# A change to a kernel

A Trainium2 kernel in Tile. Each change is traced through the code before it is run; then its result is given, and at the end why.

## The inputs

From the reference program:

~~~python
kernel_name = 'mk_adaln_ffn_d1_seqx_r2_033c92'
~~~

The reference program's inputs, by name, type and shape:

~~~text
x: float32 [32, 128, 2048]
condB_codebook: float32 [32]
L0_cond_weight: float32 [2048, 2048]
L0_cond_scale_log: float32 [2048, 16, 1]
L0_cond_lora_A: float32 [64, 2048]
L0_cond_lora_B: float32 [2048, 64]
L0_ffn_W_base: float32 [2048, 2048]
L0_ffn_b_base: float32 [2048]
L0_ffn_A_w: float32 [16, 2048]
L0_ffn_B_w: float32 [2048, 16]
L0_ffn_router_w: float32 [8, 2048]
L0_ffn_cores: float32 [8, 16, 16]
~~~

## The kernel

This version passes the check below.

~~~python
from contextlib import ExitStack
import concourse.bass as bass
import concourse.tile as tile
from concourse import mybir
from concourse.bass import ts
from concourse.masks import make_identity
from concourse._compat import with_exitstack
F32 = mybir.dt.float32
BF16 = mybir.dt.bfloat16
U16 = mybir.dt.uint16
I32 = mybir.dt.int32
AF = mybir.ActivationFunctionType
ALU = mybir.AluOpType
AX = mybir.AxisListType
PSUM = bass.MemoryType.PSUM
DRAM = bass.MemoryType.DRAM
P = 128
BIG = 3.0e38
LORA_SCALE = 32.0 / 64.0
MIX_SCALE = 32.0 / 16.0
def quantizer_tables(nc, work, const, psum, cb):
    K = cb.shape[1]
    T = K - 1
    levels = K.bit_length() - 1
    assert K == 1 << levels
    top = work.tile([P, 1], F32, name="top")
    nc.vector.tensor_reduce(top, cb, AX.X, ALU.max, apply_absolute_value=True)
    nc.vector.tensor_scalar(top, top, 1e-8, None, ALU.max)
    rtop = work.tile([P, 1], F32, name="rtop")
    nc.vector.reciprocal(rtop, top)
    nc.vector.tensor_scalar(cb, cb, rtop, None, ALU.mult)
    t = work.tile([P, T], F32, name="t")
    nc.vector.tensor_tensor(t, cb[:, 0:T], cb[:, 1:K], ALU.add)
    nc.vector.tensor_scalar(t, t, 0.5, None, ALU.mult)
    lo = work.tile([P, 1], F32, name="lo0")
    hi = work.tile([P, 1], F32, name="hi0")
    nc.vector.memset(lo, -BIG)
    nc.vector.memset(hi, BIG)
    for d in range(levels):
        n = 1 << d
        first, apart = (K >> (d + 1)) - 1, K >> d
        node = t[:, first : first + (n - 1) * apart + 1 : apart]
        lo2 = work.tile([P, n, 2], F32, name=f"lo{d + 1}")
        hi2 = work.tile([P, n, 2], F32, name=f"hi{d + 1}")
        nc.vector.tensor_copy(lo2[:, :, 0], lo)
        nc.vector.tensor_tensor(lo2[:, :, 1], lo, node, ALU.max)
        nc.vector.tensor_tensor(hi2[:, :, 0], hi, node, ALU.min)
        nc.vector.tensor_copy(hi2[:, :, 1], hi)
        lo, hi = (a.rearrange("p n c -> p (n c)") for a in (lo2, hi2))
    before = work.tile([P, T, T], F32, name="before")
    nc.gpsimd.memset(before, 0.0)
    for m in range(1, T):
        nc.gpsimd.memset(before[:, m, 0:m], 1.0)
    place = work.tile([P, T], F32, name="place")
    nc.vector.tensor_reduce(place, before, AX.X, ALU.add)
    def inner(a, n):
        return a.unsqueeze(1).to_broadcast([P, n, a.shape[1]])
    def outer(a, n):
        return a.unsqueeze(2).to_broadcast([P, a.shape[1], n])
    less = work.tile([P, T, T], F32, name="less")
    nc.vector.tensor_tensor(less, inner(t, T), outer(t, T), ALU.is_equal)
    nc.vector.tensor_tensor(before, before, less, ALU.mult)
    nc.vector.tensor_tensor(less, inner(t, T), outer(t, T), ALU.is_lt)
    nc.vector.tensor_tensor(less, less, before, ALU.add)
    rank = work.tile([P, T], F32, name="rank")
    nc.vector.tensor_reduce(rank, less, AX.X, ALU.add)
    nc.vector.tensor_tensor(less, inner(rank, T), outer(place, T), ALU.is_equal)
    nc.vector.tensor_tensor(less, less, inner(t, T), ALU.mult)
    tsort = work.tile([P, T], F32, name="tsort")
    nc.vector.tensor_reduce(tsort, less, AX.X, ALU.add)
    leaf = work.tile([P, T, K], F32, name="leaf")
    below = work.tile([P, T, K], F32, name="below")
    nc.vector.tensor_tensor(leaf, outer(tsort, K), inner(lo, T), ALU.is_ge)
    nc.vector.tensor_tensor(below, outer(tsort, K), inner(hi, T), ALU.is_lt)
    nc.vector.tensor_tensor(leaf, leaf, below, ALU.mult)
    nc.vector.tensor_tensor(leaf, leaf, inner(cb, T), ALU.mult)
    step = psum.tile([P, T], F32, name="step")
    nc.vector.tensor_reduce(step, leaf, AX.X, ALU.add)
    neg_t = const.tile([P, T], F32, name="neg_t")
    nc.vector.tensor_scalar(neg_t, tsort, -1.0, 0.0, ALU.mult, ALU.add)
    return neg_t, step
def exp_exact(nc, work, out, x):
    shape = list(x.shape)
    v = nc.vector
    v.tensor_scalar(x, x, -87.0, 88.0, ALU.max, ALU.min)
    k = work.tile(shape, F32, name="exp_k")
    half = 1.5 * 2.0**23
    v.tensor_scalar(k, x, 1.44269504088896341, half, ALU.mult, ALU.add)
    v.tensor_scalar(k, k, half, None, ALU.subtract)
    r = work.tile(shape, F32, name="exp_r")
    v.scalar_tensor_tensor(r, k, -0.693359375, x, ALU.mult, ALU.add)
    v.scalar_tensor_tensor(r, k, 2.12194440e-4, r, ALU.mult, ALU.add)
    y = work.tile(shape, F32, name="exp_y")
    v.tensor_scalar(y, r, 1.9875691500e-4, None, ALU.mult)
    for c in (1.3981999507e-3, 8.3334519073e-3, 4.1665795894e-2, 1.6666665459e-1, 5.0000001201e-1):
        v.scalar_tensor_tensor(y, y, c, r, ALU.add, ALU.mult)
    v.tensor_tensor(y, y, r, ALU.mult)
    v.tensor_tensor(y, y, r, ALU.add)
    bits = work.tile(shape, I32, name="exp_bits")
    v.tensor_scalar(bits, k, 127.0, float(1 << 23), ALU.add, ALU.mult)
    v.scalar_tensor_tensor(out, y, 1.0, bits.bitcast(F32), ALU.add, ALU.mult)
@with_exitstack
def adaln_ffn_kernel(
    ctx: ExitStack,
    tc: tile.TileContext,
    xT: bass.AP,
    codebook: bass.AP,
    weight: bass.AP,
    scale_log: bass.AP,
    lora_A: bass.AP,
    lora_B: bass.AP,
    lora_BT: bass.AP,
    wbT: bass.AP,
    bias: bass.AP,
    raT: bass.AP,
    bwT: bass.AP,
    cores: bass.AP,
    outT: bass.AP,
):
    nc = tc.nc
    D, N = xT.shape
    NS, _, NM, _ = weight.shape
    NB = wbT.shape[0]
    OQ = wbT.shape[3]
    O = NB * OQ
    BC = OQ // 4
    NOB = O // P
    NI = D // P
    R = lora_A.shape[0]
    NRA = raT.shape[2]
    Q = bwT.shape[0]
    E = NRA - Q
    K = codebook.shape[0]
    T = K - 1
    F = NM * P
    RP = 32
    TG = 1024
    HT = TG // 2
    QT = TG // 4
    NG = N // TG
    NSUB = TG // P
    OUTER = [1, 5, 6, 2, 3, 7, 4]
    INNER = [1, 6, 2, 5, 7, 3, 4]
    slot = {m: i for i, m in enumerate(OUTER)}
    place = {m: i for i, m in enumerate((1, 2, 4, 5, 6, 3, 7))}
    NK = NS // 4
    HB = NK * 2
    strip = [j * NK + k for k in range(NK) for j in range(4)]
    const = ctx.enter_context(tc.tile_pool(name="const", bufs=1))
    dram = ctx.enter_context(tc.tile_pool(name="dram", bufs=1, space=DRAM))
    rac = const.tile([P, NS, RP], F32, name="rac")
    nc.gpsimd.memset(rac, 0.0)
    cb = const.tile([P, K], F32, name="cb")
    ident = const.tile([P, P], F32, name="ident")
    ones = const.tile([P, 1], F32, name="ones")
    accs = [const.tile([P, HT], F32, name=f"accs_{h}") for h in range(2)]
    cores_sb = const.tile([P, 4, RP], F32, name="cores_sb")
    bw_sb = const.tile([P, NOB // 4, P], F32, name="bw_sb")
    def constants():
        make_identity(nc, ident)
        nc.gpsimd.memset(cores_sb, 0.0)
        nc.gpsimd.tensor_copy(ones, ident[:, Q : Q + 1])
        for j in range(1, 4):
            nc.gpsimd.tensor_tensor(ones, ones, ident[:, RP * j + Q : RP * j + Q + 1], ALU.add)
        for j in range(4):
            nc.sync.dma_start(cores_sb[:, j, 0:Q], cores)
            for rows, what in ((slice(RP * j, RP * j + Q), bwT), (slice(RP * j + Q, RP * j + Q + 1), bias)):
                nc.sync.dma_start(bw_sb[rows], what.rearrange("q (n j p) -> q j n p", j=4, p=P)[:, j])
    wc_dram = [dram.tile([P, 4, NB, 4, BC], F32, name=f"wc_dram{g}") for g in range(NK)]
    s_dram = dram.tile([7, 7, P, NK, OQ], F32, name="s_dram")
    UP = {1: 0, 2: 1, 7: 2, 4: 3}
    MORE = {5: 0, 6: 1, 3: 2}
    PAIRS = [(1, 2), (7, 4), (5, 6), (3,)]
    cols = {}
    def columns(g, b, up, more):
        cols[g, b] = {
            "up": up.rearrange("p (j b a c) -> p j b a c", j=4, b=2, a=2),
            "more": more.rearrange("p (j b a c) -> p j b a c", j=3, b=2, a=2),
        }
    def fetch(g, b):
        for j in range(4):
            ih, col = j // 2, j % 2
            nc.sync.dma_start(
                cols[g, b]["up"][:, ih::2, col],
                wc_dram[g][:, j, b].rearrange("p (h a) c -> p h a c", a=2),
            )
    def outer_w(v, g, b):
        up, more = cols[g, b]["up"], cols[g, b]["more"]
        def t(out, in0, in1, op):
            out, in0, in1 = (x.rearrange("p b a c -> p (b a c)") for x in (out, in0, in1))
            v.tensor_tensor(out, in0, in1, op)
        t(more[:, 0], up[:, 2], up[:, 3], ALU.add)
        t(more[:, 1], more[:, 0], up[:, 0], ALU.subtract)
        t(up[:, 2], up[:, 0], up[:, 2], ALU.subtract)
        t(more[:, 2], up[:, 1], more[:, 1], ALU.subtract)
    def inner_w(v, z, w11, w21, w12, w22):
        v.tensor_tensor(z[:, :, 0], w21, w22, ALU.add)
        v.tensor_tensor(z[:, :, 1], z[:, :, 0], w11, ALU.subtract)
        v.tensor_tensor(z[:, :, 3], w11, w21, ALU.subtract)
        v.tensor_tensor(z[:, :, 2], w12, z[:, :, 1], ALU.subtract)
    def some(g, b, ms):
        which, at = ("up", UP) if ms[0] in UP else ("more", MORE)
        return cols[g, b][which][:, at[ms[0]] : at[ms[0]] + len(ms)]
    def inner_some(v, g, b, ms, z):
        z = z.rearrange("p (o m c) -> p o m c", o=2, m=4)
        y = some(g, b, ms)
        inner_w(v, z[:, 0 : len(ms)], *(y[:, :, c, a] for c in range(2) for a in range(2)))
        cols[g, b][ms] = z
    def put(g, b, ms, q=nc.sync):
        c = ts(b, BC)
        y, z = some(g, b, ms), cols[g, b][ms]
        step = slot[ms[-1]] - slot[ms[0]] or 1
        to = s_dram[slot[ms[0]] : slot[ms[-1]] + 1 : step].rearrange("k m p g o -> p k m g o")
        for n in range(len(ms)):
            q.dma_start(to[:, n, 1:3, g, c], y[:, n, 1])
            q.dma_start(to[:, n, 3:7, g, c], z[:, n])
        q.dma_start(to[:, :, 0, g, c], y[:, :, 0, 0])
    with ExitStack() as sa:
        sa.enter_context(tc.manual_schedule())
        lap = sa.enter_context(tc.tile_pool(name="lap", bufs=4))
        big = sa.enter_context(tc.tile_pool(name="big", bufs=1))
        wcp = sa.enter_context(tc.tile_pool(name="wcp", bufs=3))
        wpool = sa.enter_context(tc.tile_pool(name="wpool", bufs=2))
        psum_t = sa.enter_context(tc.tile_pool(name="psum_t", bufs=1, space=PSUM))
        psum_d = sa.enter_context(tc.tile_pool(name="psum_d", bufs=1, space=PSUM))
        psum_m = sa.enter_context(tc.tile_pool(name="psum_m", bufs=3, space=PSUM))
        psum_a = sa.enter_context(tc.tile_pool(name="psum_a", bufs=2, space=PSUM))
        acc = [psum_a.tile([P, HT], F32, tag="acc", name=f"acc_{h}") for h in range(2)]
        ca = sa.enter_context(tc.tile_pool(name="ca", bufs=1))
        scale = ca.tile([P, NS, NM], F32, name="scale")
        rscale = ca.tile([P, NS, NM], F32, name="rscale")
        lora_BT_sb = ca.tile([2 * R, 2, 4, P], F32, name="lora_BT_sb")
        zp = sa.enter_context(tc.tile_pool(name="zp", bufs=2))
        strips = {}
        def load_w(i):
            w = wpool.tile([P, NM, P], F32, tag="w", name=f"w_{i}")
            nc.sync.dma_start(w, weight[strip[i]])
            strips.setdefault(i, {})["w"] = w
        def load_la(i):
            la = lap.tile([2 * R, P], F32, tag="la", name=f"la_{i}")
            for h in range(2):
                nc.sync.dma_start(la[h * R : h * R + R], lora_A[:, ts(strip[i], P)])
            strips.setdefault(i, {})["la"] = la
        with tc.tile_pool(name="tables", bufs=1) as tables:
            log = tables.tile([P, NS * NM], F32, name="log")
            nc.scalar.dma_start(log, scale_log.rearrange("p s m -> p (s m)"))
            for h in range(2):
                nc.scalar.dma_start(
                    lora_BT_sb[h * R : h * R + R], lora_BT.rearrange("r (f h n p) -> r h f n p", h=2, n=4, p=P)[:, h]
                )
            nc.sync.dma_start(cb, codebook.partition_broadcast(P))
            load_w(0)
            for i in range(3):
                load_la(i)
            load_w(1)
            exp_exact(nc, tables, scale.rearrange("p s m -> p (s m)"), log)
            nc.vector.reciprocal(rscale, scale)
            neg_t, step = quantizer_tables(nc, tables, const, psum_t, cb)
        mpool = sa.enter_context(tc.tile_pool(name="mpool", bufs=2))
        ypool = sa.enter_context(tc.tile_pool(name="ypool", bufs=1))
        apool = sa.enter_context(tc.tile_pool(name="apool", bufs=3))
        spool = sa.enter_context(tc.tile_pool(name="spool", bufs=2))
        xsp = sa.enter_context(tc.tile_pool(name="xsp", bufs=4))
        cl = sa.enter_context(tc.tile_pool(name="cl", bufs=1))
        lora_B_sb = zp.tile([P, NM, R], F32, tag="z", name="lora_B_sb")
        nc.sync.dma_start(lora_B_sb, lora_B.rearrange("(m p) r -> p m r", p=P))
        NST = NB // 2
        wb = []
        for b in range(NST):
            t = big.tile([P, NM, OQ], F32, name=f"wb_{b}")
            for h in range(2):
                m = ts(h, NM // 2)
                (nc.sync if h == 0 else nc.scalar).dma_start(t[:, m, :], wbT[b][:, m, :])
            wb.append(t)
        ra_sb = cl.tile([P, NM, NRA], F32, name="ra_sb")
        nc.sync.dma_start(ra_sb, raT)
        NC = 4
        CM = NM // NC
        stream = [(b, c) for c in range(NC) for b in range(NST, NB)]
        stream += [(b, c) for b in range(NST, NB) for c in range(NC)] * NS
        pieces = []
        def load_piece(q=nc.sync):
            if len(pieces) < len(stream):
                b, c = stream[len(pieces)]
                t = wcp.tile([P, CM, OQ], F32, tag="wbp", name=f"wbp_{len(pieces)}")
                q.dma_start(t, wbT[b][:, ts(c, CM), :])
                pieces.append(t)
        for _ in range(3):
            load_piece()
        taken = iter(range(len(stream)))
        def delta(i, f):
            d = psum_d.tile([P, NM // 2, P], F32, tag="d", name=f"d_{i}_{f}")
            for n in range(4):
                for h in range(2):
                    rows = slice(h * R, h * R + R)
                    nc.tensor.matmul(
                        d[:, 4 * h + n, :], lora_BT_sb[rows, f, n, :], strips[i]["la"][rows],
                        start=True, stop=True,
                    )
            strips[i]["d"] = d
        def half(i, f, t):
            return strips[i][t][:, ts(f, NM // 2), :]
        def new_a(i):
            strips[i]["a"] = apool.tile([P, NM, P], F32, tag="a", name=f"a_{i}")
        def scaled(i, f):
            if f == 0:
                new_a(i)
            nc.scalar.mul(half(i, f, "a"), strips[i]["d"], LORA_SCALE)
        def normalize(i, f):
            w = half(i, f, "w")
            if i == 0:
                nc.vector.scalar_tensor_tensor(w, strips[i]["d"], LORA_SCALE, w, ALU.mult, ALU.add)
            else:
                nc.gpsimd.tensor_tensor(w, w, half(i, f, "a"), ALU.add)
            r = rscale[:, strip[i], ts(f, NM // 2)]
            nc.gpsimd.tensor_tensor(w, w, r.unsqueeze(2).to_broadcast([P, NM // 2, P]), ALU.mult)
        def first_level(i):
            a = strips[i]["a"]
            nc.gpsimd.tensor_copy(a.rearrange("p m i -> p (m i)"), cb[:, 0:1].to_broadcast([P, F]))
        def quantize(i, at):
            q = strips[i]["w"].rearrange("p m i -> p (m i)")
            a = strips[i]["a"].rearrange("p m i -> p (m i)")
            for r in range(T):
                above = mpool.tile([P, F], BF16, tag="above", name=f"above_{i}_{r}")
                nc.scalar.activation(above, q, AF.Relu, bias=neg_t[:, r : r + 1])
                nc.vector.copy_predicated(
                    a, above.bitcast(U16), step[:, r : r + 1].to_broadcast([P, F])
                )
                for do in at.get(r, []):
                    do()
        def straight_through(i):
            for h in range(2):
                m = ts(h, NM // 2)
                w, a = strips[i]["w"][:, m, :], strips[i]["a"][:, m, :]
                sc = scale[:, strip[i], m].unsqueeze(2).to_broadcast([P, NM // 2, P])
                v = nc.vector if i == NS - 1 and h == 0 else nc.gpsimd
                v.tensor_tensor(a, a, w, ALU.subtract)
                v.tensor_tensor(a, a, w, ALU.add)
                v.tensor_tensor(a, a, sc, ALU.mult)
        lora_c = cl.tile([2 * R, NB // 2, OQ], F32, name="lora_c")
        lora_r = cl.tile([R, NRA], F32, name="lora_r")
        def lora_columns(pair):
            ps = psum_m.tile([P, OQ], F32, tag="m", name=f"lc_{pair}")
            for c in range(NC):
                bs = (2 * pair, 2 * pair + 1)
                t = [wb[b][:, ts(c, CM), :] if b < NST else pieces[next(taken)] for b in bs]
                for m in range(CM):
                    for h in range(2):
                        nc.tensor.matmul(
                            ps[h * R : h * R + R],
                            lora_B_sb[:, CM * c + m, :],
                            t[h][:, m, :],
                            start=c == 0 and m == 0,
                            stop=c == NC - 1 and m == CM - 1,
                            tile_position=(0, h * R),
                            skip_group_check=True,
                        )
                if bs[1] >= NST:
                    load_piece()
                    load_piece()
            nc.scalar.mul(lora_c[:, pair, :], ps, LORA_SCALE)
        def lora_router():
            ps = psum_m.tile([P, OQ], F32, tag="m", name="lc_r")
            for m in range(NM):
                nc.tensor.matmul(
                    ps[:R, :NRA], lora_B_sb[:, m, :], ra_sb[:, m, :], start=(m == 0), stop=(m == NM - 1)
                )
            nc.scalar.mul(lora_r, ps[:R, :NRA], LORA_SCALE)
        def low_rank(i, b, ps):
            rows = slice(b % 2 * R, b % 2 * R + R)
            nc.tensor.matmul(ps, strips[i]["la"][rows], lora_c[rows, b // 2, :], start=False, stop=True)
        def multiply(i, b, c):
            if c == 0:
                strips[i][b] = psum_m.tile([P, OQ], F32, tag="m", name=f"m_{i}_{b}")
            ps = strips[i][b]
            t = wb[b][:, ts(c, CM), :] if b < NST else pieces[next(taken)]
            for m in range(CM):
                nc.tensor.matmul(
                    ps, strips[i]["a"][:, CM * c + m, :], t[:, m, :], start=c == 0 and m == 0, stop=False
                )
            if c == NC - 1:
                low_rank(i, b, ps)
            if b >= NST:
                load_piece(nc.scalar if i == NS - 1 else nc.sync)
        def multiply_router(i):
            ps = psum_m.tile([P, OQ], F32, tag="m", name=f"m_{i}_r")
            for m in range(NM):
                nc.tensor.matmul(
                    ps[:, :NRA], strips[i]["a"][:, m, :], ra_sb[:, m, :], start=(m == 0), stop=False
                )
            nc.tensor.matmul(ps[:, :NRA], strips[i]["la"][:R], lora_r, start=False, stop=True)
            strips[i]["r"] = ps
        def keep(i, b):
            out = spool.tile([P, 4, BC], F32, tag="out", name=f"out_{i}_{b}")
            nc.scalar.copy(out.rearrange("p q c -> p (q c)"), strips[i][b])
            (nc.scalar if i == NS - 1 else nc.sync).dma_start(wc_dram[i // 4][:, i % 4, b], out)
        def keep_router(i):
            nc.scalar.copy(rac[:, strip[i], 0:NRA], strips[i]["r"][:, :NRA])
        def load_route(i):
            strips[i]["x"] = []
            for n in range(4):
                x = xsp.tile([P, 2 * HT], F32, tag="xs", name=f"xs_{i}_{n}")
                nc.sync.dma_start(x, xT[ts(strip[i], P), ts(n, 2 * HT)])
                strips[i]["x"].append(x)
        def route(i):
            for n in range(8):
                j = n % 4
                nc.tensor.matmul(
                    acc[n // 4][RP * j : RP * j + RP],
                    rac[:, strip[i], :],
                    strips[i]["x"][n // 2][:, ts(n % 2, HT)],
                    start=i == 0,
                    stop=i == NS - 1,
                    tile_position=(0, RP * j),
                    skip_group_check=True,
                )
        first = {}
        def first_fetch(h):
            g = NK - 1
            t = ypool.tile([P, 2048], F32, tag="up", name=f"first_{h}")
            z = ypool.tile([P, 1536], F32, tag="more", name=f"first_z_{h}")
            first[h] = (
                t[:, 0:1024].rearrange("p (b a k c) -> p b a k c", b=2, a=2, k=2),
                z[:, 0:1024].rearrange("p (o m c) -> p o m c", o=1, m=4),
            )
            for col in range(2):
                for a in range(2):
                    nc.sync.dma_start(first[h][0][:, col, a], wc_dram[g][:, col, ts(h, 2), a])
        def first_make(h):
            y, z = first[h]
            y = y.rearrange("p b a k c -> p b a (k c)")
            inner_w(nc.gpsimd, z, *(y[:, c : c + 1, a] for c in range(2) for a in range(2)))
        def first_put(h):
            y, z = first[h]
            y = y.rearrange("p b a k c -> p b a (k c)")
            c = ts(h, 2 * BC)
            to = s_dram[slot[1]].rearrange("m p g o -> p m g o")
            nc.sync.dma_start(to[:, 0, NK - 1, c], y[:, 0, 0])
            nc.sync.dma_start(to[:, 1:3, NK - 1, c], y[:, 1])
            nc.sync.dma_start(to[:, 3:7, NK - 1, c], z[:, 0])
        made = {5: [(0, 0)], 6: [(0, 1)], 7: [(0, 2)], 8: [(0, 3)], 9: [(1, 0)], 10: [(1, 1)],
                11: [(1, 2)], 12: [(1, 3)], 13: [(2, 0), (2, 1)], 14: [(2, 2), (2, 3)]}
        new_a(0)
        first_level(0)
        for f in range(2):
            delta(0, f)
            normalize(0, f)
        constants()
        for i in range(NS):
            at = {}
            def behind(r, f, *args):
                at.setdefault(r, []).append(lambda: f(*args))
            if i > 1:
                route(i - 2)
            if i + 1 < NS:
                delta(i + 1, 0)
                if i > 0:
                    behind(3, load_w, i + 1)
                behind(4, scaled, i + 1, 0)
                behind(8, normalize, i + 1, 0)
                behind(21, scaled, i + 1, 1)
                behind(23, normalize, i + 1, 1)
                behind(26, first_level, i + 1)
            if i > 1:
                behind(1, keep, i - 2, 1)
                behind(1, keep, i - 2, 3)
            if i > 0:
                behind(9, load_route, i - 1)
                for c in range(NC):
                    for b in (2, 0):
                        behind(2 + 3 * c, multiply, i - 1, b, c)
                behind(13, multiply_router, i - 1)
                if i + 1 < NS:
                    behind(13, delta, i + 1, 1)
                behind(16, keep, i - 1, 0)
                behind(17, keep, i - 1, 2)
                for c in range(NC):
                    for b in (3, 1):
                        behind((17, 19, 22, 25)[c], multiply, i - 1, b, c)
                behind(18, keep_router, i - 1)
                if i + 2 < NS:
                    behind(20, load_la, i + 2)
            else:
                behind(13, delta, i + 1, 1)
                behind(24, lora_columns, 0)
                behind(26, lora_columns, 1)
                behind(28, lora_router)
            for n, (g, b) in enumerate(made.get(i, [])):
                step_of = (10, 11, 14, 15, 17, 19, 22) if len(made[i]) == 1 else (
                    (4, 5, 8, 9, 10, 12, 14) if n == 0 else (17, 18, 21, 22, 24, 26, 29)
                )
                def begin(g, b):
                    columns(
                        g, b,
                        ypool.tile([P, 2048], F32, tag="up", name=f"up_{g}_{b}"),
                        ypool.tile([P, 1536], F32, tag="more", name=f"more_{g}_{b}"),
                    )
                    fetch(g, b)
                def inner_pair(g, b, ms):
                    z = zp.tile([P, 1024], F32, tag="z", name=f"z_{g}_{b}_{ms[0]}")
                    inner_some(nc.gpsimd, g, b, ms, z)
                behind(3 if len(made[i]) == 1 else 15 * n + 1, begin, g, b)
                r = step_of
                behind(r[0], outer_w, nc.gpsimd, g, b)
                behind(r[1], inner_pair, g, b, PAIRS[0])
                behind(r[1], inner_pair, g, b, PAIRS[1])
                behind(r[2], put, g, b, PAIRS[0])
                behind(r[3], put, g, b, PAIRS[1])
                behind(r[4], inner_pair, g, b, PAIRS[2])
                behind(r[4], inner_pair, g, b, PAIRS[3])
                behind(r[5], put, g, b, PAIRS[2])
                behind(r[6], put, g, b, PAIRS[3])
            if i == NS - 1:
                for h in range(2):
                    behind(9 * h + 2, first_fetch, h)
                    behind(9 * h + 6, first_make, h)
                    behind(9 * h + 9, first_put, h)
            quantize(i, at)
            straight_through(i)
        last = NS - 1
        route(last - 1)
        load_route(last)
        keep(last - 1, 1)
        keep(last - 1, 3)
        for bs in ((2, 0), (3, 1)):
            for c in range(NC):
                for b in bs:
                    multiply(last, b, c)
            if bs[0] == 2:
                multiply_router(last)
            for b in reversed(bs):
                keep(last, b)
            if bs[0] == 2:
                keep_router(last)
        route(last)
        for h in range(2):
            nc.scalar.copy(accs[h], acc[h])
    ctx.enter_context(tc.manual_schedule())
    def pool(name, bufs=1, **kwargs):
        return ctx.enter_context(tc.tile_pool(name=name, bufs=bufs, reuse_waits="tile", **kwargs))
    xpA = pool("xpA")
    mpU = pool("mpU")
    xp = pool("xp")
    tp = pool("tp")
    xrp = pool("xrp", 2)
    stp = pool("stp", 3)
    mp5 = pool("mp5")
    cp = pool("cp", 3)
    mpC = pool("mpC")
    mp1 = pool("mp1")
    up = pool("up")
    rp = pool("rp")
    ps_z = pool("ps_z", 3, space=PSUM)
    ps_m = pool("ps_m", 2, space=PSUM)
    home = {"M1": mp1, "M5": mp5, "U2": mpU, "C12": mpC}
    xTr = xT.rearrange("(c p) t -> p c t", p=P)
    outr = outT.rearrange("(c p) t -> p c t", p=P)
    state = {}
    live = {}
    def load_x(tag, g, ih, th):
        x = (xpA if tag == "xA" else xp).tile([P, HB, HT], F32, tag=tag, name=f"{tag}_{g}_{ih}{th}")
        for h in range(2):
            c = ts(h, HB // 2)
            nc.sync.dma_start(x[:, c], xTr[:, ts(2 * ih + h, HB // 2), ts(2 * g + th, HT)])
        live[tag] = x
    def load_s(n):
        k, m = OUTER[n // 7 % 7], INNER[n % 7]
        s = stp.tile([P, NK, OQ], F32, tag="s", name=f"s_{n}")
        nc.sync.dma_start(s, s_dram[slot[k], place[m]])
        state["s", n] = s
    def blk(x, a, b):
        return x[:, a * NK : (a + 1) * NK, b * QT : (b + 1) * QT]
    def outer(out, in0, in1, piece):
        c = ts(piece, HB // 4)
        nc.vector.tensor_tensor(live[out][:, c], live[in0][:, c], live[in1][:, c], ALU.subtract)
    OPERAND = {1: "xA", 5: "xB", 6: "xC", 2: "xA", 3: "xB", 7: "xA", 4: "xC"}
    def inner(n, t):
        x = live[OPERAND[OUTER[n % 7]]]
        out = tp.tile([P, NK, QT], F32, tag=f"t{t}", name=f"t{t}_{n}")
        state["t", n, t] = out
        in0, in1 = {
            1: lambda: (blk(x, 0, 1), blk(x, 0, 0)),
            2: lambda: (blk(x, 1, 1), state["t", n, 1]),
            3: lambda: (blk(x, 1, 1), blk(x, 0, 1)),
            4: lambda: (state["t", n, 2], blk(x, 1, 0)),
        }[t]()
        nc.vector.tensor_tensor(out, in0, in1, ALU.subtract)
    def product(n):
        o, m = n // 7, INNER[n % 7]
        x = live[OPERAND[OUTER[o % 7]]]
        rhs = {1: (0, 0), 2: (1, 0), 3: (1, 1)}.get(m)
        rhs = blk(x, *rhs) if rhs else state["t", o, {4: 4, 5: 1, 6: 2, 7: 3}[m]]
        s = state["s", n]
        more = m in (2, 3)
        key = {1: "a", 2: "a", 6: "b", 5: "c", 3: "c", 7: "d", 4: "e"}[m]
        if not more:
            state["z", o, key] = ps_z.tile([P, NK, QT], F32, tag="z", name=f"z_{n}")
        z = state["z", o, key]
        per = 512 // QT
        for c in range(NK):
            for k in range(NK):
                nc.tensor.matmul(
                    z[:, c, :],
                    s[:, k, ts(c, P)],
                    rhs[:, k, :],
                    start=not more and k == 0 and c % per == 0,
                    stop=k == NK - 1 and c % per == per - 1,
                    skip_group_check=True,
                )
    def bufs(g):
        return {t: state.get((t, g)) for t in ("M1", "M5", "U2", "C12")}
    def new(t, g):
        state[t, g] = home[t].tile([P, HB, HT], F32, tag=t, name=f"{t}_{g}")
        return state[t, g]
    def temp(t, o):
        state[t, o] = up.tile([P, NK, QT], F32, tag=t, name=f"{t}_{o}")
        return state[t, o]
    def block(g, o, a, b, ps, how):
        kind = OUTER[o % 7]
        add = ALU.subtract if kind == 4 else ALU.add
        t = {1: "M1", 5: "M5", 6: "U2", 2: "M1", 3: "C12", 7: "U2", 4: "U2"}[kind]
        dst = blk(state[t, g], a, b)
        if kind in (1, 5):
            nc.scalar.copy(dst, ps) if how is None else how(dst)
        elif kind == 6:
            m1 = blk(state["M1", g], a, b)
            if how is None:
                nc.vector.tensor_tensor(dst, ps, m1, ALU.add)
            else:
                how(dst)
                nc.gpsimd.tensor_tensor(dst, dst, m1, ALU.add)
        elif how is None:
            nc.vector.tensor_tensor(dst, dst, ps, add)
        else:
            c = cp.tile([P, NK, QT], F32, tag="c", name=f"c_{o}_{a}{b}")
            how(c)
            nc.gpsimd.tensor_tensor(dst, dst, c, add)
    def after(n):
        o, m = n // 7, INNER[n % 7]
        g = o // 7
        z = {k: state.get(("z", o, k)) for k in "abcde"}
        if m == 1:
            if OUTER[o % 7] in (1, 5, 6):
                new({1: "M1", 5: "M5", 6: "U2"}[OUTER[o % 7]], g)
            nc.scalar.copy(temp("m1", o), z["a"])
        elif m == 6:
            nc.vector.tensor_tensor(temp("u2", o), z["b"], state["m1", o], ALU.add)
        elif m == 2:
            block(g, o, 0, 0, z["a"], None)
        elif m == 5:
            nc.scalar.copy(temp("m5", o), z["c"])
        elif m == 7:
            nc.vector.tensor_tensor(temp("u3", o), z["d"], state["u2", o], ALU.add)
            block(
                g, o, 1, 1, None,
                lambda d: nc.gpsimd.tensor_tensor(d, state["u3", o], state["m5", o], ALU.add),
            )
        elif m == 3:
            block(
                g, o, 0, 1, None,
                lambda d: nc.vector.tensor_tensor(d, z["c"], state["u2", o], ALU.add),
            )
        elif m == 4:
            block(
                g, o, 1, 0, None,
                lambda d: nc.vector.tensor_tensor(d, state["u3", o], z["e"], ALU.subtract),
            )
    def join(t, g, parts):
        u = state["U2", g]
        m5 = state["M5", g]
        out = new("C12", g) if t == "C12" else m5
        for a in range(2):
            for b in range(2):
                nc.gpsimd.tensor_tensor(blk(out, a, b), blk(u, a, b), blk(m5, a, b), ALU.add)
    def logits(g):
        ps = ps_m.tile([P, 4, P], F32, tag="m", name=f"ra_{g}")
        for n in range(4):
            nc.tensor.matmul(ps[:, n], accs[g // 2][:, ts(n, P)], ident, start=True, stop=True)
        state["ra", g] = ps
    def softmax(g):
        ra = rp.tile([P, NSUB, NRA], F32, tag="ra", name=f"ra_sb_{g}")
        for h in range(2):
            c = RP * (2 * (g % 2) + h)
            nc.vector.tensor_copy(ra[:, 4 * h : 4 * h + 4, :], state["ra", g][:, :, c : c + NRA])
        lg = ra[:, :, Q:NRA]
        stat = rp.tile([P, NSUB], F32, tag="stat", name=f"stat_{g}")
        nc.vector.tensor_reduce(stat, lg, AX.X, ALU.max)
        e = rp.tile([P, NSUB, E], F32, tag="e", name=f"e_{g}")
        nc.vector.tensor_tensor(e, lg, stat.unsqueeze(2).to_broadcast([P, NSUB, E]), ALU.subtract)
        nc.scalar.activation(e, e, AF.Exp)
        total = rp.tile([P, NSUB], F32, tag="total", name=f"total_{g}")
        nc.vector.tensor_reduce(total, e, AX.X, ALU.add)
        nc.vector.reciprocal(total, total)
        nc.vector.tensor_tensor(e, e, total.unsqueeze(2).to_broadcast([P, NSUB, E]), ALU.mult)
        z = rp.tile([P, NSUB, E, Q], F32, tag="zt", name=f"zt_{g}")
        for j in range(NSUB):
            nc.vector.tensor_tensor(
                z[:, j],
                e[:, j, :].unsqueeze(2).to_broadcast([P, E, Q]),
                ra[:, j, 0:Q].unsqueeze(1).to_broadcast([P, E, Q]),
                ALU.mult,
            )
        state["zt", g] = z.rearrange("p j e r -> p j (e r)")
    def flip(g, h):
        z = state["zt", g]
        ps = ps_m.tile([P, HT], F32, tag="m", name=f"zt_ps_{g}_{h}")
        for j in range(4):
            nc.tensor.transpose(ps[:, ts(j, P)], z[:, 4 * h + j, :], ident)
        nc.scalar.copy(z[:, 4 * h : 4 * h + 4, :].rearrange("p j c -> p (j c)"), ps)
    def mix(g, h):
        if h == 0:
            state["mx", g] = rp.tile([P, TG], F32, tag="mx", name=f"mx_{g}")
        ps = ps_m.tile([P, HT], F32, tag="m", name=f"mx_ps_{g}_{h}")
        zt = state["zt", g][:, 4 * h : 4 * h + 4, :].rearrange("p j c -> p (j c)")
        nc.tensor.matmul(ps, cores_sb.rearrange("p g q -> p (g q)"), zt, start=True, stop=True)
        nc.scalar.activation(
            state["mx", g][:, ts(h, HT)], ps, AF.Identity, bias=ones, scale=MIX_SCALE
        )
    def rest(t, g, ph, th, pair):
        out = state[t, g]
        c = slice(2 * pair, 2 * pair + 2)
        for d in range(2):
            ob = HB * ph + 2 * pair + d
            j = ob % 4
            ps = ps_m.tile([P, HT], F32, tag="m", name=f"r_{t}_{g}_{pair}{d}")
            nc.tensor.matmul(
                ps,
                bw_sb[RP * j : RP * j + Q + 1, ob // 4, :],
                state["mx", g][RP * j : RP * j + Q + 1, ts(th, HT)],
                start=True,
                stop=True,
            )
            state["r", d] = ps
        for d in range(2):
            o = out[:, 2 * pair + d, :]
            nc.vector.tensor_tensor(o, o, state["r", d], ALU.add)
        nc.gpsimd.tensor_tensor(out[:, c], out[:, c], state["xr", t, pair], ALU.add)
    def load_r(t, g, ph, th, pair):
        xr = xrp.tile([P, 2, HT], F32, tag="xr", name=f"xr_{t}_{g}_{pair}")
        nc.sync.dma_start(xr, xTr[:, HB * ph + 2 * pair : HB * ph + 2 * pair + 2, ts(2 * g + th, HT)])
        state["xr", t, pair] = xr
    def store(t, g, ph, th, pair):
        c = HB * ph + 2 * pair
        nc.sync.dma_start(outr[:, c : c + 2, ts(2 * g + th, HT)], state[t, g][:, 2 * pair : 2 * pair + 2])
    early, late = {}, {}
    def at(where, n, f, *args):
        where.setdefault(n, []).append((f, args))
    at(early, 1, lambda g: load_x("xC", g, 1, 1))
    at(early, 8, lambda g: load_x("xA", g, 1, 0))
    at(early, 15, lambda g: load_x("xB", g, 1, 1))
    at(early, 29, lambda g: load_x("xA", g, 0, 1))
    at(early, 43, lambda g: g + 1 < NG and (load_x("xA", g + 1, 0, 0), load_x("xB", g + 1, 0, 1)))
    for i in range(4):
        at(late, 1 + i, lambda g, i: outer("xB", "xB", "xA", i), i)
        at(late, 8 + i, lambda g, i: outer("xC", "xC", "xB", i), i)
        at(late, 22 + i, lambda g, i: outer("xC", "xC", "xA", i), i)
        at(late, 30 + i, lambda g, i: outer("xA", "xB", "xA", i), i)
    at(late, 12, logits)
    at(late, 12, softmax)
    at(late, 15, lambda g: (flip(g, 0), flip(g, 1)))
    at(late, 17, lambda g: (mix(g, 0), mix(g, 1)))
    at(late, 22, lambda g: join("C12", g, None))
    at(late, 43, lambda g: join("C22", g, None))
    for t, n, ph, th in (("M1", 29, 0, 0), ("C12", 36, 0, 1), ("M5", 44, 1, 1), ("U2", 50, 1, 0)):
        for pair in range(4):
            at(late, n + pair - 1, lambda g, *a: load_r(a[0], g, *a[1:]), t, ph, th, pair)
            at(late, n + pair, lambda g, *a: rest(a[0], g, *a[1:]), t, ph, th, pair)
            at(late, n + pair + 2, lambda g, *a: store(a[0], g, *a[1:]), t, ph, th, pair)
    def last_fetch(b, t):
        buf = home[t].tile([P, 4096], F32, tag=t, name=f"last_{b}")
        columns(NK - 1, b, buf[:, 0:2048], buf[:, 2048:3584])
        fetch(NK - 1, b)
    def last_make(b, q):
        v, g = nc.vector, NK - 1
        outer_w(v, g, b)
        for pair in (((5, 6), (2, 7)), ((3,), (4,))):
            for ms in pair:
                inner_some(v, g, b, ms, cp.tile([P, 1024], F32, tag="c", name=f"lz_{b}_{ms[0]}"))
            for ms in pair:
                put(g, b, ms, q)
    NP = 49
    total = NP * NG
    for n in range(3):
        load_s(n)
    load_x("xA", 0, 0, 0)
    last_fetch(0, "U2")
    last_fetch(2, "M5")
    last_make(0, nc.sync)
    last_make(2, nc.sync)
    load_x("xB", 0, 0, 1)
    last_fetch(1, "C12")
    last_fetch(3, "U2")
    for t in (1, 2):
        inner(0, t)
    begun = {
        0: [lambda: last_make(1, nc.gpsimd)],
        1: [lambda: last_make(3, nc.gpsimd)],
    }
    def do(where, n):
        for g in range(NG):
            for f, args in where.get(n - NP * g, []):
                f(g, *args)
    for n in range(total + 8):
        do(early, n)
        o, j = n // 7, n % 7
        if n < total:
            product(n)
        do(late, n)
        for f in begun.get(n, []):
            f()
        if o < total // 7:
            if j == 0:
                inner(o, 3)
            if j == 2:
                inner(o, 4)
            if j in (5, 6) and o + 1 < total // 7:
                inner(o + 1, j - 4)
        if n + 3 < total and n < total:
            load_s(n + 3)
        if 1 <= n <= total:
            after(n - 1)
def _layouts(
    x, condB_codebook, L0_cond_weight, L0_cond_scale_log, L0_cond_lora_A, L0_cond_lora_B,
    L0_ffn_W_base, L0_ffn_b_base, L0_ffn_A_w, L0_ffn_B_w, L0_ffn_router_w, L0_ffn_cores,
):
    import numpy as np
    a = {k: np.asarray(v) for k, v in locals().items() if k != "np"}
    O, D = a["L0_cond_weight"].shape
    nm, ns, nb = O // P, D // P, 4
    ra = np.concatenate([a["L0_ffn_A_w"], a["L0_ffn_router_w"]], axis=0)
    return {
        "xT": a["x"].reshape(-1, D).T,
        "codebook": a["condB_codebook"],
        "weight": a["L0_cond_weight"].reshape(nm, P, ns, P).transpose(2, 1, 0, 3),
        "scale_log": a["L0_cond_scale_log"].reshape(nm, P, ns).transpose(1, 2, 0),
        "lora_A": a["L0_cond_lora_A"],
        "lora_B": a["L0_cond_lora_B"],
        "lora_BT": a["L0_cond_lora_B"].T,
        "wbT": a["L0_ffn_W_base"].T.reshape(nm, P, 4, nb, -1).transpose(3, 1, 0, 2, 4).reshape(nb, P, nm, -1),
        "bias": a["L0_ffn_b_base"].reshape(1, -1),
        "raT": ra.T.reshape(nm, P, -1).transpose(1, 0, 2),
        "bwT": a["L0_ffn_B_w"].T,
        "cores": a["L0_ffn_cores"].reshape(-1, a["L0_ffn_cores"].shape[2]),
    }
def kernel(**inputs):
    import numpy as np
    import concourse.bacc as bacc
    from concourse.bass_utils import run_bass_kernel_spmd
    shape = np.asarray(inputs["x"]).shape
    nc = bacc.Bacc("TRN2", target_bir_lowering=False, num_devices=1)
    arrays, args = {}, []
    for name, v in _layouts(**inputs).items():
        v = np.ascontiguousarray(v)
        arrays[f"in_{name}"] = v
        args.append(
            nc.dram_tensor(f"in_{name}", v.shape, mybir.dt.from_np(v.dtype), kind="ExternalInput").ap()
        )
    n, d = shape[0] * shape[1], shape[2]
    args.append(nc.dram_tensor("outT", (d, n), F32, kind="ExternalOutput").ap())
    with tile.TileContext(nc) as tc:
        adaln_ffn_kernel(tc, *args)
    r = run_bass_kernel_spmd(nc, [arrays], core_ids=[0])
    return np.ascontiguousarray(r.results[0]["outT"].T).reshape(shape)
~~~

## The check

Each version is built for the chip and then run in the instruction-level simulator with its race detector on. The run must end, and the outputs must be finite and agree with the reference within bounds. A version can fail by a data race, a semaphore race, a deadlock, NaN or inf, wrong values, a read of memory that it has not written, or a refusal by the build. The simulator fills memory that was never written with NaN and refuses most reads of bytes that still belong to an earlier tile. Tile gives a tile its slot at its first write; tiles of one tag take their slots in the order in which the code first writes them, while other ready work may be reordered; a deadlock over slots is found when the kernel is built.

## Change 1, to the kernel above

~~~diff
--- before.py
+++ after.py
@@ -140,7 +140,7 @@
     NG = N // TG
     NSUB = TG // P
     OUTER = [1, 5, 6, 2, 3, 7, 4]
-    INNER = [1, 6, 2, 5, 7, 3, 4]
+    INNER = [1, 6, 5, 2, 7, 3, 4]
     slot = {m: i for i, m in enumerate(OUTER)}
     place = {m: i for i, m in enumerate((1, 2, 4, 5, 6, 3, 7))}
     NK = NS // 4
@@ -165,7 +165,10 @@
         for j in range(4):
             nc.sync.dma_start(cores_sb[:, j, 0:Q], cores)
             for rows, what in ((slice(RP * j, RP * j + Q), bwT), (slice(RP * j + Q, RP * j + Q + 1), bias)):
-                nc.sync.dma_start(bw_sb[rows], what.rearrange("q (n j p) -> q j n p", j=4, p=P)[:, j])
+                nc.sync.dma_start(
+                    bw_sb[rows].rearrange("q (f n) p -> q f n p", n=2),
+                    what.rearrange("q (f j n p) -> q j f n p", j=4, n=2, p=P)[:, j],
+                )
     wc_dram = [dram.tile([P, 4, NB, 4, BC], F32, name=f"wc_dram{g}") for g in range(NK)]
     s_dram = dram.tile([7, 7, P, NK, OQ], F32, name="s_dram")
     UP = {1: 0, 2: 1, 7: 2, 4: 3}
@@ -378,6 +381,8 @@
                 nc.tensor.matmul(
                     ps, strips[i]["a"][:, CM * c + m, :], t[:, m, :], start=c == 0 and m == 0, stop=False
                 )
+            if c == 0 and b == strip[i] % 4:
+                nc.tensor.matmul(ps[:, ts(strip[i] // 4, BC)], ident, ident, start=False, stop=False)
             if c == NC - 1:
                 low_rank(i, b, ps)
             if b >= NST:
@@ -542,7 +547,6 @@
     mpU = pool("mpU")
     xp = pool("xp")
     tp = pool("tp")
-    xrp = pool("xrp", 2)
     stp = pool("stp", 3)
     mp5 = pool("mp5")
     cp = pool("cp", 3)
@@ -550,8 +554,7 @@
     mp1 = pool("mp1")
     up = pool("up")
     rp = pool("rp")
-    ps_z = pool("ps_z", 3, space=PSUM)
-    ps_m = pool("ps_m", 2, space=PSUM)
+    ps_z = pool("ps_z", 4, space=PSUM)
     home = {"M1": mp1, "M5": mp5, "U2": mpU, "C12": mpC}
     xTr = xT.rearrange("(c p) t -> p c t", p=P)
     outr = outT.rearrange("(c p) t -> p c t", p=P)
@@ -585,26 +588,52 @@
             4: lambda: (state["t", n, 2], blk(x, 1, 0)),
         }[t]()
         nc.vector.tensor_tensor(out, in0, in1, ALU.subtract)
+    KEY = {1: "a", 2: "a", 6: "b", 5: "c", 3: "c", 7: "d", 4: "e"}
+    PER = HT // QT
+    def new_z(n):
+        o, m = n // 7, INNER[n % 7]
+        state["z", o, KEY[m]] = ps_z.tile([P, NK, QT], F32, tag="z", name=f"z_{n}")
     def product(n):
         o, m = n // 7, INNER[n % 7]
         x = live[OPERAND[OUTER[o % 7]]]
         rhs = {1: (0, 0), 2: (1, 0), 3: (1, 1)}.get(m)
         rhs = blk(x, *rhs) if rhs else state["t", o, {4: 4, 5: 1, 6: 2, 7: 3}[m]]
         s = state["s", n]
-        more = m in (2, 3)
-        key = {1: "a", 2: "a", 6: "b", 5: "c", 3: "c", 7: "d", 4: "e"}[m]
+        mixed = OUTER[o % 7] in MIXED
+        more = m in (2, 3) or mixed and m in (7, 4)
         if not more:
-            state["z", o, key] = ps_z.tile([P, NK, QT], F32, tag="z", name=f"z_{n}")
-        z = state["z", o, key]
-        per = 512 // QT
+            new_z(n)
+        z = state["z", o, KEY[m]]
         for c in range(NK):
             for k in range(NK):
                 nc.tensor.matmul(
                     z[:, c, :],
                     s[:, k, ts(c, P)],
                     rhs[:, k, :],
-                    start=not more and k == 0 and c % per == 0,
-                    stop=k == NK - 1 and c % per == per - 1,
+                    start=not more and k == 0 and c % PER == 0,
+                    stop=k == NK - 1 and c % PER == PER - 1 and not (mixed and m in (2, 3)),
+                    skip_group_check=True,
+                )
+        if mixed and m in (2, 3):
+            mixture(n)
+    MIXED = {2: (0, 0), 3: (0, 1), 7: (1, 1), 4: (1, 2)}
+    def mixture(n):
+        o, m = n // 7, INNER[n % 7]
+        g = o // 7
+        ph, th = MIXED[OUTER[o % 7]]
+        new_z(n + 1)
+        ends = ((KEY[2], 0, 0), (KEY[7], 1, 1)) if m == 2 else ((KEY[3], 0, 1), (KEY[4], 1, 2))
+        for turn in range(2):
+            for i in range(4):
+                key, a, b = ends[i // 2]
+                c = 2 * (i % 2) + turn
+                rows = slice(RP * i, RP * i + Q + 1)
+                nc.tensor.matmul(
+                    state["z", o, key][:, c, :],
+                    bw_sb[rows, 2 * ph + turn, :],
+                    state["mx", g][rows, th, b, :],
+                    start=i // 2 == 1 and turn == 0,
+                    stop=i // 2 == 0 and turn == 1,
                     skip_group_check=True,
                 )
     def bufs(g):
@@ -655,11 +684,18 @@
                 g, o, 1, 1, None,
                 lambda d: nc.gpsimd.tensor_tensor(d, state["u3", o], state["m5", o], ALU.add),
             )
+            if OUTER[o % 7] == 4:
+                dst = blk(state["U2", g], 1, 0)
+                nc.gpsimd.tensor_tensor(dst, dst, state["u3", o], ALU.subtract)
         elif m == 3:
             block(
                 g, o, 0, 1, None,
                 lambda d: nc.vector.tensor_tensor(d, z["c"], state["u2", o], ALU.add),
             )
+        elif m == 4 and OUTER[o % 7] == 4:
+            for h in range(2):
+                dst = blk(state["U2", g], 1, 0)[:, 2 * h : 2 * h + 2]
+                nc.vector.tensor_tensor(dst, dst, z["e"][:, 2 * h : 2 * h + 2], ALU.add)
         elif m == 4:
             block(
                 g, o, 1, 0, None,
@@ -673,7 +709,7 @@
             for b in range(2):
                 nc.gpsimd.tensor_tensor(blk(out, a, b), blk(u, a, b), blk(m5, a, b), ALU.add)
     def logits(g):
-        ps = ps_m.tile([P, 4, P], F32, tag="m", name=f"ra_{g}")
+        ps = ps_z.tile([P, 2 * NK, P], F32, tag="z", name=f"ra_{g}")
         for n in range(4):
             nc.tensor.matmul(ps[:, n], accs[g // 2][:, ts(n, P)], ident, start=True, stop=True)
         state["ra", g] = ps
@@ -681,7 +717,7 @@
         ra = rp.tile([P, NSUB, NRA], F32, tag="ra", name=f"ra_sb_{g}")
         for h in range(2):
             c = RP * (2 * (g % 2) + h)
-            nc.vector.tensor_copy(ra[:, 4 * h : 4 * h + 4, :], state["ra", g][:, :, c : c + NRA])
+            nc.vector.tensor_copy(ra[:, 4 * h : 4 * h + 4, :], state["ra", g][:, 0:4, c : c + NRA])
         lg = ra[:, :, Q:NRA]
         stat = rp.tile([P, NSUB], F32, tag="stat", name=f"stat_{g}")
         nc.vector.tensor_reduce(stat, lg, AX.X, ALU.max)
@@ -701,48 +737,40 @@
                 ALU.mult,
             )
         state["zt", g] = z.rearrange("p j e r -> p j (e r)")
-    def flip(g, h):
+    def flip(g):
         z = state["zt", g]
-        ps = ps_m.tile([P, HT], F32, tag="m", name=f"zt_ps_{g}_{h}")
-        for j in range(4):
-            nc.tensor.transpose(ps[:, ts(j, P)], z[:, 4 * h + j, :], ident)
-        nc.scalar.copy(z[:, 4 * h : 4 * h + 4, :].rearrange("p j c -> p (j c)"), ps)
-    def mix(g, h):
-        if h == 0:
-            state["mx", g] = rp.tile([P, TG], F32, tag="mx", name=f"mx_{g}")
-        ps = ps_m.tile([P, HT], F32, tag="m", name=f"mx_ps_{g}_{h}")
-        zt = state["zt", g][:, 4 * h : 4 * h + 4, :].rearrange("p j c -> p (j c)")
-        nc.tensor.matmul(ps, cores_sb.rearrange("p g q -> p (g q)"), zt, start=True, stop=True)
-        nc.scalar.activation(
-            state["mx", g][:, ts(h, HT)], ps, AF.Identity, bias=ones, scale=MIX_SCALE
-        )
-    def rest(t, g, ph, th, pair):
-        out = state[t, g]
-        c = slice(2 * pair, 2 * pair + 2)
-        for d in range(2):
-            ob = HB * ph + 2 * pair + d
-            j = ob % 4
-            ps = ps_m.tile([P, HT], F32, tag="m", name=f"r_{t}_{g}_{pair}{d}")
+        ps = ps_z.tile([P, NSUB, P], F32, tag="z", name=f"zt_ps_{g}")
+        for j in range(NSUB):
+            nc.tensor.transpose(ps[:, j], z[:, j, :], ident)
+        nc.scalar.copy(z, ps)
+    def mix(g):
+        mx = rp.tile([P, 3, 3, QT], F32, tag="mx", name=f"mx_{g}")
+        ps = ps_z.tile([P, 2, HT], F32, tag="z", name=f"mx_ps_{g}")
+        for h in range(2):
+            zt = state["zt", g][:, 4 * h : 4 * h + 4, :].rearrange("p j c -> p (j c)")
             nc.tensor.matmul(
-                ps,
-                bw_sb[RP * j : RP * j + Q + 1, ob // 4, :],
-                state["mx", g][RP * j : RP * j + Q + 1, ts(th, HT)],
-                start=True,
-                stop=True,
+                ps[:, h], cores_sb.rearrange("p g q -> p (g q)"), zt, start=True, stop=True
             )
-            state["r", d] = ps
-        for d in range(2):
-            o = out[:, 2 * pair + d, :]
-            nc.vector.tensor_tensor(o, o, state["r", d], ALU.add)
-        nc.gpsimd.tensor_tensor(out[:, c], out[:, c], state["xr", t, pair], ALU.add)
-    def load_r(t, g, ph, th, pair):
-        xr = xrp.tile([P, 2, HT], F32, tag="xr", name=f"xr_{t}_{g}_{pair}")
-        nc.sync.dma_start(xr, xTr[:, HB * ph + 2 * pair : HB * ph + 2 * pair + 2, ts(2 * g + th, HT)])
-        state["xr", t, pair] = xr
-    def store(t, g, ph, th, pair):
-        c = HB * ph + 2 * pair
-        nc.sync.dma_start(outr[:, c : c + 2, ts(2 * g + th, HT)], state[t, g][:, 2 * pair : 2 * pair + 2])
-    early, late = {}, {}
+            nc.scalar.activation(
+                mx[:, h, 0:2].rearrange("p b c -> p (b c)"), ps[:, h], AF.Identity, bias=ones,
+                scale=MIX_SCALE,
+            )
+        nc.vector.tensor_tensor(mx[:, 2, 0:2], mx[:, 1, 0:2], mx[:, 0, 0:2], ALU.subtract)
+        nc.vector.tensor_tensor(mx[:, :, 2], mx[:, :, 1], mx[:, :, 0], ALU.subtract)
+        state["mx", g] = mx
+    def store(t, g, ph, th, a, b):
+        c = HB * ph + NK * a
+        to = outr[:, c : c + NK, (2 * g + th) * HT + b * QT : (2 * g + th) * HT + (b + 1) * QT]
+        nc.sync.dma_start(to, blk(state[t, g], a, b))
+    def store_half(t, g, ph, th, a):
+        c = HB * ph + NK * a
+        nc.sync.dma_start(outr[:, c : c + NK, ts(2 * g + th, HT)], state[t, g][:, ts(a, NK)])
+    def store_last(t, g, ph, th):
+        c = HB * ph + NK
+        for h in range(2):
+            to = outr[:, c + 2 * h : c + 2 * h + 2, (2 * g + th) * HT : (2 * g + th) * HT + QT]
+            nc.sync.dma_start(to, blk(state[t, g], 1, 0)[:, 2 * h : 2 * h + 2])
+    early, late, last = {}, {}, {}
     def at(where, n, f, *args):
         where.setdefault(n, []).append((f, args))
     at(early, 1, lambda g: load_x("xC", g, 1, 1))
@@ -757,15 +785,16 @@
         at(late, 30 + i, lambda g, i: outer("xA", "xB", "xA", i), i)
     at(late, 12, logits)
     at(late, 12, softmax)
-    at(late, 15, lambda g: (flip(g, 0), flip(g, 1)))
-    at(late, 17, lambda g: (mix(g, 0), mix(g, 1)))
+    at(late, 15, flip)
+    at(late, 17, mix)
     at(late, 22, lambda g: join("C12", g, None))
     at(late, 43, lambda g: join("C22", g, None))
-    for t, n, ph, th in (("M1", 29, 0, 0), ("C12", 36, 0, 1), ("M5", 44, 1, 1), ("U2", 50, 1, 0)):
-        for pair in range(4):
-            at(late, n + pair - 1, lambda g, *a: load_r(a[0], g, *a[1:]), t, ph, th, pair)
-            at(late, n + pair, lambda g, *a: rest(a[0], g, *a[1:]), t, ph, th, pair)
-            at(late, n + pair + 2, lambda g, *a: store(a[0], g, *a[1:]), t, ph, th, pair)
+    for t, n, ph, th in (("M1", 29, 0, 0), ("C12", 36, 0, 1), ("M5", 44, 1, 1)):
+        for a in range(2):
+            at(late, n + 2 * a, lambda g, *a: store_half(a[0], g, *a[1:]), t, ph, th, a)
+    at(late, 47, lambda g: store("U2", g, 1, 0, 0, 0))
+    at(late, 49, lambda g: (store("U2", g, 1, 0, 0, 1), store("U2", g, 1, 0, 1, 1)))
+    at(last, 49, lambda g: store_last("U2", g, 1, 0))
     def last_fetch(b, t):
         buf = home[t].tile([P, 4096], F32, tag=t, name=f"last_{b}")
         columns(NK - 1, b, buf[:, 0:2048], buf[:, 2048:3584])
@@ -800,7 +829,7 @@
         for g in range(NG):
             for f, args in where.get(n - NP * g, []):
                 f(g, *args)
-    for n in range(total + 8):
+    for n in range(total + 1):
         do(early, n)
         o, j = n // 7, n % 7
         if n < total:
@@ -819,6 +848,7 @@
             load_s(n + 3)
         if 1 <= n <= total:
             after(n - 1)
+        do(last, n)
 def _layouts(
     x, condB_codebook, L0_cond_weight, L0_cond_scale_log, L0_cond_lora_A, L0_cond_lora_B,
     L0_ffn_W_base, L0_ffn_b_base, L0_ffn_A_w, L0_ffn_B_w, L0_ffn_router_w, L0_ffn_cores,
~~~

### Trace

1. Hunks in order.
   - `INNER` becomes `[1, 6, 5, 2, 7, 3, 4]`.
   - The `bw_sb` load uses the order `(f j n p)`.
   - `multiply` gains an `ident` x `ident` matmul into one 128-column block of its bank.
   - `xrp` and `ps_m` go; `ps_z` has 4 buffers.
   - `product` splits off `new_z`; `mixture` adds `bw_sb` x `mx` into the z tiles.
   - `after` gets a special (1,0) block for outer kind 4.
   - `logits`, `flip` and `mix` use tag `z`; `mx` is `[P,3,3,QT]`.
   - `rest` and `load_r` go; three stores and the list `last` arrive; the loop ends at `total + 1`.

2. Sizes. `made` reaching strip 14 and the d tile's index `4 * h + n` fit NS = NM = 16, so NK = 4, HB = 8, OQ = 512, BC = 128, QT = 256. A z tile is 4x256x4 = 4096 B, two banks. Four make 8 banks, as 3x2 + 2 did. SBUF: `xrp` frees 2x4096 B and `mx` grows from 4096 to 9216 B, so the sum shrinks.

3. Does the identity replace the residual x? `wbT` is built by `reshape(nm, P, 4, nb, -1).transpose(3, 1, 0, 2, 4)`, so buffer b, column block q is output chunk 4q + b. The test `b == strip[i] % 4` with `ts(strip[i] // 4, BC)` gives 4q + b = strip: the diagonal. Strip 6 uses b = 2, q = 1. It runs once per strip (c == 0), after the m = 0 matmul with start=True covered the whole bank, so it adds. `ident` is written in `constants()` before the loop over strips, and the first multiply is in trip i = 1. The residual then passes through the Strassen sums in fp32.

4. `bw_sb`: output block 8f + 2j + n now sits in rows 32j.. at index 2f + n; NOB // 4 = 4 = 2x2, and shapes match for both `bwT` and `bias`. `mixture` reads rows RP*i, index 2ph + turn, which is block 8ph + 2i + turn. Its target is half i // 2, chunk 2(i % 2) + turn: i = 3, turn = 1 gives chunk 7, half 1, c = 3. Correct.

5. Algebra of the mix. Outer: C11 ends with kind 2, (0,0); C12 with kind 3, (0,1); U2 after kind 7 feeds C22, (1,1); C21 = U2 - M4, so M4 must carry th1 - th0, which is `mx[:, 2]`. Inner: a gets b0, d gets b1 and flows through u3 into (1,1), c gets b1, e gets index 2 = b1 - b0 because (1,0) is u3 - e. The bias row is 1 in plain entries and 0 in differences, so it cancels exactly where needed. All nine `mx` entries are written: four by activations, two by the th difference, three by the b difference.

6. Flags in `mixture`. The new tile's first matmuls are i = 2 (c = 0, bank 0) and i = 3 (c = 2, bank 1), both start=True on turn 0; turn 1 writes c = 1 and 3 with the bits clear and overwrites. Product 7 or 4 then has `more` true and adds everywhere. `new_z(n + 1)` follows m = 2 or 3, and INNER puts 7 after 2 and 4 after 3, so the key is right. The old ends a and c were already written in full, so start=False adds.

7. Do different row tiles meet in a bank? The Trainium skill's PSUM page says different row tiles may not write one bank at the same time. Turn 0 targets: row tile 0 a-bank 0, row tile 1 a-bank 1, row tile 2 d-bank 0, row tile 3 d-bank 1; turn 1 keeps each in its own bank. The neighbours in `product` use all 128 rows, which overlap every row tile, and the TensorE page has matmuls complete in program order. `c = 2 * (i % 2) + turn` closes this.

8. Slots of tag z, by emission order. Within an o: j=0 a, j=1 b, j=2 c, then d (j=3 if mixed, else 4), then e (j=5 or 6). b is released by `after` at j=2, a at j=4, d at j=5, c at j=6, e at the next j=0. At mixed d, a and c live; at mixed e, c and d. Peak 3. Insertions: n = 12 logits with c, d live; n = 15 flip with a, b; n = 17 mix with a, c. Each is evacuated at once, so 4 slots suffice. Strict rotation would give mix a's slot at n = 17 (a, b, zt, c, mx) while `after` of m=2 comes at 18. Tile allocates from a pool of free slots, and b's and zt's are free, so no cycle follows.

9. Reordered INNER. m5 is copied at j=3, before product 3 adds to c at j=5. t1 from the previous o serves j=2; t4 is made at j=2 after t2; t3 at j=0 serves j=4. `place[m]` addresses S by m. The first loads now include m = 5 as n = 2: `first_put` writes positions 0, 1:3 and 3:7 of outer 1, hence all seven.

10. Kind 4, block (1,0): at m = 7 dst -= u3, at m = 4 dst += e in two halves of two chunks. This equals dst - (u3 - e). GpSimd touches only SBUF; VectorE takes one PSUM input.

11. Timing of `mx`: written at n = 17, first read at n = 24, last at 47, before the next group's write at 66. In `flip`, `nc.scalar.copy(z, ps)` has shapes [P,8,128] on both sides and overwrites z after the transposes, under Tile's tracking.

12. Stores. M1 completes at 28, stored 29 and 31; C12 at 35, stored 36 and 38; M5 joined at 43, stored 44 and 46, and U2 is first changed by kind 4 at 46. U2: (0,0) made at 46, stored 47; (1,1) at 47 and (0,1) at 48, stored 49; (1,0) is made by `after(48)` at 49, and `do(last, n)` follows it. For the last group n = total is inside `range(total + 1)`. Four blocks cover U2; rebinding `last` hurts nothing, since its integer use is over.

13. Weighing: no fault was found. The riskiest spots are the shared z slots at n = 17, closed by two slots already free, and the row tiles in shared z tiles, closed by the bank choice in step 7. The forecast is a pass.

Verdict before the run: it passes the check (chance of passing: 82 in 100).

### Result

The version passed the check. It also gave the right result on a Trainium2 chip.

## Why change 1 passed

A near version failed with a data race:

~~~text
PsumBankConflict: PSUM bank conflict (core 0): PE WRITE(z_21_6018) and the earlier PE WRITE(z_21_6018) both use PSUM bank 2, partitions 0-31, and nothing orders them: the earlier instruction is PE instruction #2255 and engine PE is only synchronized with PE instructions through #2206. PSUM collision: two Tensor Engine matmuls from different row tiles (stationary operands at SBUF partitions 0 and 32, tiling mode 32x128) write the same PSUM bank quadrant (partitions 0-127 and 0-127) without ordering. The PE array runs different row tiles of one tiling mode concurrently; on trn2 this is NRT error 1004 (PSUM_COLLISION) at 4 or more fp32 columns per matmul and silently wrong sums at 1-2 columns.
[cut]
~~~

From that version to this one:

~~~diff
--- before.py
+++ after.py
@@ -166,5 +166,8 @@
             nc.sync.dma_start(cores_sb[:, j, 0:Q], cores)
             for rows, what in ((slice(RP * j, RP * j + Q), bwT), (slice(RP * j + Q, RP * j + Q + 1), bias)):
-                nc.sync.dma_start(bw_sb[rows], what.rearrange("q (n j p) -> q j n p", j=4, p=P)[:, j])
+                nc.sync.dma_start(
+                    bw_sb[rows].rearrange("q (f n) p -> q f n p", n=2),
+                    what.rearrange("q (f j n p) -> q j f n p", j=4, n=2, p=P)[:, j],
+                )
     wc_dram = [dram.tile([P, 4, NB, 4, BC], F32, name=f"wc_dram{g}") for g in range(NK)]
     s_dram = dram.tile([7, 7, P, NK, OQ], F32, name="s_dram")
@@ -624,9 +627,9 @@
             for i in range(4):
                 key, a, b = ends[i // 2]
-                c = 2 * (i % 2) + (turn ^ i // 2)
-                rows = slice(RP * c, RP * c + Q + 1)
+                c = 2 * (i % 2) + turn
+                rows = slice(RP * i, RP * i + Q + 1)
                 nc.tensor.matmul(
                     state["z", o, key][:, c, :],
-                    bw_sb[rows, (HB * ph + NK * a) // 4, :],
+                    bw_sb[rows, 2 * ph + turn, :],
                     state["mx", g][rows, th, b, :],
                     start=i // 2 == 1 and turn == 0,
~~~

The easiest place to break is `mixture`, whose matmuls read only a strip of rows and write into banks of the z tiles. The rule is on the PSUM skill page and in the message: different row tiles may not write one bank at once.

The near version had `c = 2 * (i % 2) + (turn ^ i // 2)` with `rows = slice(RP * c, RP * c + Q + 1)`. For i = 0, turn 0 reads rows from 0 and writes chunk 0; turn 1 reads rows from 32 and writes chunk 1. Two 256-column fp32 chunks fill one 2 KiB bank, so both hit the first bank of tile a. The message fits: `z_21_6018` is that tile for o = 3, with stationary operands at partitions 0 and 32. It does not name the loop trips, but only i = 0 supplies those two row tiles there.

Now `rows = slice(RP * i, RP * i + Q + 1)` and `c = 2 * (i % 2) + turn` give row tile i one bank: a first, a second, new tile first, new tile second. The values stay right because the `bw_sb` load changed with it: block 8f + 2j + n sits in rows 32j at index 2f + n, and `2 * ph + turn` picks block 8ph + 2i + turn.

The trace in hindsight. The forecast was right. Step 7 decided it: its four row tiles and four banks recount correctly for both turns, and that is the fault of the near version. Step 4 supplies the other half, the matching block order: i = 3, turn = 1 is chunk 7, half 1, c = 3.

The run settles step 8: at n = 17 only a and c are live of four slots, and the build found no deadlock. It also supports the start flags of step 6, the sign of the mix in step 5 and the diagonal in step 3, since values agreed in the simulator and on the chip.

To carry over. When matmuls on 32-row strips accumulate into shared PSUM tiles, list for every trip the row strip and the bank it writes, and check that no bank receives two different strips without ordering; then check that the weight layout still delivers the block each chunk needs.
